# A change to a kernel

A Trainium2 kernel in raw Bass. Each change is traced through the code before it is run; then its result is given, and at the end why.

## The inputs

The reference program's inputs, by name, type and shape:

~~~text
L0_attn_x: float32 [16, 256, 128]
L0_attn_W: float32 [128, 512]
L0_attn_b: float32 [512]
L0_attn_input_bias: float32 [128]
L0_attn_scale: float32 [128]
L0_ffn_rW1: float32 [64, 128]
L0_ffn_rb1: float32 [64]
L0_ffn_ln_g: float32 [64]
L0_ffn_ln_b: float32 [64]
L0_ffn_rW2: float32 [8, 64]
L0_ffn_rb2: float32 [8]
L0_ffn_qW: float32 [8, 128, 128]
L0_ffn_qb: float32 [8, 128]
L0_ffn_kW: float32 [8, 128, 128]
L0_ffn_kb: float32 [8, 128]
L0_ffn_vW: float32 [8, 128, 128]
L0_ffn_vb: float32 [8, 128]
L0_ffn_oW: float32 [8, 128, 128]
L0_ffn_ob: float32 [8, 128]
~~~

## The kernel

This version passes the check below. Parts that the changes do not touch are left out, as marked.

~~~python
import concourse.bass as bass
from concourse import mybir
from contextlib import ExitStack
fp32 = mybir.dt.float32
bf16 = mybir.dt.bfloat16
u32 = mybir.dt.uint32
ALU = mybir.AluOpType
ACT = mybir.ActivationFunctionType
AX = mybir.AxisListType
B, T, D = 16, 256, 128
TILES = B * T // 128
NE, H, DH = 8, 16, 8
R = D // 2
PAIRS = H // 2
UNITS = 2 * PAIRS
CAP = 10.0
SCALE = float(DH) ** -0.5
NSMALL = 11
TOP_STEPS = 7
LAST = B * PAIRS - 1
def xlstm_moe_attention(nc, x, W, b4, ib, scale, rW1, rb1, ln_g, ln_b, rW2, rb2,
                        qW, qb, kW, kb, vW, vb, oW, ob, out):
    ctx = ExitStack()
    with ctx:
        def sb(name, shape, dt=fp32):
            return ctx.enter_context(nc.sbuf_tensor(name, shape, dt))
        def ps(name, shape):
            return ctx.enter_context(nc.psum_tensor(name, shape, fp32))
        def sem(name):
            return ctx.enter_context(nc.semaphore(name))
        w_gates = sb("w_gates", [128, 4 * D])
# ... lines 32 to 36 left out
        rw1 = sb("rw1", [128, R])
        rw2 = sb("rw2", [2 * R, 2 * NE])
        rb1_bc = sb("rb1_bc", [128, R])
# ... lines 40 to 42 left out
        q_w = sb("q_w", [128, H * NE * DH])
        k_w = sb("k_w", [128, H * NE * DH])
        v_w = sb("v_w", [128, H * NE * DH])
        o_w = sb("o_w", [128, PAIRS * D])
# ... lines 47 to 49 left out
        ob_w = sb("ob_w", [128, D])
        ident = sb("ident", [128, 128])
        expand = sb("expand", [128, 2 * 128], bf16)
# ... lines 53 to 57 left out
        mask = sb("mask", [128, B * 2 * T], bf16)
# ... lines 59 to 62 left out
        x_n = sb("x_n", [128, T])
        x_nT = sb("x_nT", [128, T])
# ... lines 65 to 86 left out
        x_n2 = sb("x_n2", [128, T])
        x_hT = sb("x_hT", [128, T])
        hr = sb("hr", [128, 2 * R])
# ... lines 90 to 94 left out
        hr_b = sb("hr_b", [128, 2 * R])
        hr_T = sb("hr_T", [128, 128])
# ... lines 97 to 103 left out
        goh = sb("goh", [128, 2 * 128])
        ohT = sb("ohT", [128, T], bf16)
        g_T = sb("g_T", [128, T])
        g_cur = sb("g_cur", [128, T])
        x_cur = sb("x_cur", [128, T])
# ... lines 109 to 111 left out
        prob = [sb(f"prob{i}", [128, 1024]) for i in range(8)]
        probT = [sb(f"probT{i}", [128, 1024]) for i in range(4)]
# ... lines 114 to 116 left out
        o_m = sb("o_m", [128, 2 * T])
        o_sum = sb("o_sum", [128, PAIRS * T])
        ps_s = [ps(f"ps_s{i}", [128, 1024]) for i in range(2)]
        ps_t = [ps(f"ps_t{i}", [128, 512]) for i in range(2)]
        ps_v = ps("ps_v", [128, 512])
        ps_m = ps("ps_m", [128, 512])
        names = """x_in x_first x_next w_in w_first w_small kb_ready zero ident_ready consts b_ready tail_zero expand_ready
        stats1 mv1_ready ve1_ready rs1_ready xn_ready xn_ps xnT_ready fi_ps th_ready ei_ready oz_ps oz_ready
        sfa_ready sf_ready m_ready n_ready nm_ready dn_ready rdn_ready ez_ready c_ready h_ready
        h_ps ssq_ready htok_ready ms_ready rms_ready h3_ready x1_ready stats2 mv2_ready ve2_ready rs2_ready xn2_ready
# ... lines 127 to 132 left out
        def seq(tab, g, per):
            return tab[:, bass.ds(g * per, per)]
        def bc(ap, n):
            return ap.rearrange("p (a o) -> p a o", o=1).to_broadcast([ap.shape[0], ap.shape[1], n])
        def tile2(ap):
            return ap.rearrange("p (a b) -> p a b", a=2)
        def over_tiles(ap):
            return ap.rearrange("p (o r) -> p o r", o=1).to_broadcast([128, 2, ap.shape[1]])
        def exists(n):
            return not isinstance(n, int) or 0 <= n <= LAST
# ... lines 143 to 171 left out
        def _(pool):
# ... lines 173 to 208 left out
            def cycle(b, p, q2, q1, q0):
                n = PAIRS * b + p
                if q2 is not None and p == 0:
                    rsqrt(rms, ms, "ms_ready", "rms_ready", q2)
                if q2 is not None and p == 1:
                    rsqrt(rs2, ve2, "ve2_ready", "rs2_ready", q2)
                if q0 is not None and p == 2:
                    rsqrt(rs1, ve1, "ve1_ready", "rs1_ready", q0)
                if q2 is not None and p == 6:
                    pool.wait_ge(s["v_ps"], n + 2)
                    pool.wait_ge(s["xhT_ready"], q2 + 1)
                if exists(n - 4):
                    summed(n - 4, (p - 4) % PAIRS, b if p >= 4 else b - 1)
                if q2 is not None and p == 6:
                    tokens_in(q2)
                if q2 is not None and p == 3:
                    rsqrt(rs3, ve3, "ve3_ready", "rs3_ready", q2)
                if q1 is not None and p == 4:
                    input_times_z(q1)
                if exists(n - 1):
                    scaled(n - 1, (p - 1) % PAIRS, 0)
                    scaled(n - 1, (p - 1) % PAIRS, 1)
# ... lines 231 to 259 left out
        def _(act):
# ... lines 261 to 266 left out
            act.mul(b_ti[:, :], b_ti[:, :], 1.0 / CAP).then_inc(s["b_ready"], 1)
            act.mul(b_no[:, :], b_gates[:, 2:3], -1.0).then_inc(s["b_ready"], 1)
            act.wait_ge(s["b_ready"], 3)
            def normed_t(q):
                act.wait_ge(s["xn_ps"], q + 1)
                act.activation(x_nT[:, :], ps_v[:, 0:T], ACT.Copy).then_inc(s["xnT_ready"], 1)
            def forget_input(q):
                act.wait_ge(s["fi_ps"], q + 1)
                act.activation(e_f[:, :], ps_m[:, 0:T], ACT.Exp, bias=b_gates[:, 1:2])
                act.activation(th_i[:, :], ps_m[:, T:2 * T], ACT.Tanh, bias=b_ti[:, 0:1],
                               scale=1.0 / CAP).then_inc(s["th_ready"], 1)
# ... lines 278 to 280 left out
            def output_z(q, bank=ps_m):
                act.wait_ge(s["oz_ps"], q + 1)
                act.activation(g_o[:, :], bank[:, 0:T], ACT.Exp, bias=b_no[:, 0:1], scale=-1.0)
                act.activation(g_z[:, :], bank[:, T:2 * T], ACT.Tanh, bias=b_gates[:, 3:4]).then_inc(s["oz_ready"], 1)
            def hidden_tokens(q, bank=ps_m):
                act.wait_ge(s["h_ps"], q + 1)
                for j in range(2):
                    act.activation(sq[:, j * 128:(j + 1) * 128], bank[:, j * 128:(j + 1) * 128], ACT.Square,
                                   accum_out=ssq[:, j:j + 1]).then_inc(s["ssq_ready"], 1)
                act.activation(h_tok[:, :], bank[:, 0:T], ACT.Copy).then_inc(s["htok_ready"], 1)
            def routed_t(q):
                act.wait_ge(s["xn2_ps"], q + 1)
                act.activation(x_hT[:, :], ps_v[:, 0:T], ACT.Copy).then_inc(s["xhT_ready"], 1)
            def router_hidden_t(q):
                act.wait_ge(s["hrT_ps"], q + 1)
                act.activation(hr_T[:, :], ps_v[:, 0:128], ACT.Relu).then_inc(s["hrT_ready"], 1)
            def gate_exp(q):
                act.wait_ge(s["diff_ready"], q + 1)
                act.activation(ediff[:, :], diff[:, :], ACT.Exp).then_inc(s["ediff_ready"], 1)
            def choices_t(q):
                act.wait_ge(s["goh_ps"], q + 1)
                act.activation(ohT[:, :], ps_m[:, 0:T], ACT.Copy).then_inc(s["ohT_ready"], 1)
                if not (isinstance(q, int) and q == 0):
                    act.wait_ge(s["gcur_ready"], q)
                act.activation(g_T[:, :], ps_m[:, 0:T], ACT.Copy).then_inc(s["gT_ready"], 1)
            def k_evac(n, p):
                act.wait_ge(s["q_ready"], n + 1)
                act.activation(k_m[p % 2][:, :], ps_m[:, T:2 * T], ACT.Identity, bias=k_b[:, p:p + 1],
                               scale=SCALE).then_inc(s["k_ready"], 1)
            def exp(n, p, r, c):
                u = 2 * (p % 4) + r
                if c == 0:
                    act.wait_ge(s["negmax_ready"], 2 * n + r + 1)
                act.activation(prob[u][:, c * T:(c + 1) * T], ps_s[r][:, c * T:(c + 1) * T], ACT.Exp,
                               bias=negmax[:, u * 4 + c:u * 4 + c + 1],
                               accum_out=den[:, u * 4 + c:u * 4 + c + 1]).then_inc(s["probs_ready"], 1)
            def to_sbuf(n, p, r, h):
                act.wait_ge(s["pT_ps"], 4 * n + 2 * r + h + 1)
                act.activation(probT[2 * (p % 2) + r][:, h * 512:(h + 1) * 512], ps_t[h][:, :], ACT.Copy).then_inc(s["pT_ready"], 1)
            def cycle(b, p, q2, q1, q0):
                n = PAIRS * b + p
                late = isinstance(n, int) and n in (1, 2)
                if q1 is not None and p == 1 and not late:
                    normed_t(q1)
                if q2 is not None and p == 2 and not late:
                    routed_t(q2)
                if q1 is not None and p == 3:
                    input_exp(q1)
                if q2 is not None and p == 4:
                    router_hidden_t(q2)
                if q2 is not None and p == 5:
                    gate_exp(q2)
                exp(n, p, 0, 0)
                exp(n, p, 0, 1)
                if late and p == 1:
                    normed_t(q1)
                if late and p == 2:
                    routed_t(q2)
                if exists(n - 2):
                    to_sbuf(n - 2, (p - 2) % PAIRS, 0, 0)
                    to_sbuf(n - 2, (p - 2) % PAIRS, 0, 1)
                if exists(n + 1):
                    k_evac(n + 1, (p + 1) % PAIRS)
                exp(n, p, 0, 2)
                exp(n, p, 0, 3)
                for c in range(4):
                    exp(n, p, 1, c)
                if q1 is not None and p == 1:
                    forget_input(q1)
                if q1 is not None and p == 2:
                    output_z(q1)
                if q2 is not None and p == 6:
                    choices_t(q2)
                if q1 is not None and p == 7:
                    hidden_tokens(q1)
                if exists(n - 2):
                    to_sbuf(n - 2, (p - 2) % PAIRS, 1, 0)
                    to_sbuf(n - 2, (p - 2) % PAIRS, 1, 1)
            normed_t(0)
            forget_input(0)
            input_exp(0)
            output_z(0, ps_s[0])
            normed_t(1)
            act.wait_ge(s["sf_ready"], 4)
            forget_input(1)
            act.wait_ge(s["n_ready"], 1)
# ... lines 367 to 370 left out
            hidden_tokens(0, ps_s[1])
            act.wait_ge(s["w_small"], 16 * NSMALL)
            act.mul(k_b[:, :], k_b[:, :], SCALE).then_inc(s["kb_ready"], 1)
            routed_t(0)
            router_hidden_t(0)
            gate_exp(0)
            act.wait_ge(s["kb_ready"], 1)
            act.wait_ge(s["qk_ps"], 1)
            act.activation(k_m[0][:, :], ps_s[0][:, T:2 * T], ACT.Identity, bias=k_b[:, 0:1],
                           scale=SCALE).then_inc(s["k_ready"], 1)
            choices_t(0)
            hidden_tokens(1, ps_t[0])
            for p in range(PAIRS):
                cycle(0, p, 1, 2, 3)
# ... lines 385 to 398 left out
        def _(dve):
# ... lines 400 to 474 left out
                for j in range(2):
                    dve.tensor_scalar(x_n2[:, j * D:(j + 1) * D], x_tiles(q)[j], mv2[:, 2 * j:2 * j + 1],
                                      rs2[:, j:j + 1], ALU.subtract, ALU.mult).then_inc(s["xn2_ready"], 1)
            def router_hidden(q):
                dve.wait_ge(s["hr_ps"], q + 1)
                dve.tensor_tensor(tile2(hr[:, :]), tile2(ps_v[:, 0:2 * R]), over_tiles(rb1_bc[:, :]),
                                  ALU.add).then_inc(s["hr_ready"], 1)
            def router_moments(q):
                dve.wait_ge(s["hr_ready"], q + 1)
                moments(st3, mv3, ve3, [hr[:, j * R:(j + 1) * R] for j in range(2)], "stats3", "mv3_ready", "ve3_ready", q)
# ... lines 485 to 494 left out
            def logits(q):
                dve.wait_ge(s["lg_ps"], q + 1)
                dve.tensor_tensor(tile2(lg[:, :]), tile2(ps_m[:, 0:2 * NE]), over_tiles(rb2_bc[:, :]),
                                  ALU.add).then_inc(s["lg_ready"], 1)
# ... lines 499 to 533 left out
                assert steps[0] == TOP_STEPS
                dve.tensor_tensor(tile2(goh[:, :])[:, :, 2 * NE:3 * NE], tile2(g_e[:, 0:2 * NE]), tile2(g_e[:, 2 * NE:4 * NE]),
                                  ALU.add).then_inc(s["goh_ready"], 1)
            def masks(q):
                dve.wait_ge(s["mask_ps"], q + 1)
                dve.tensor_scalar(seq(mask, q, 2 * T), ps_v[:, :], 1.0, None, ALU.mult).then_inc(s["mask_ready"], 1)
            def q_evac(n, p, b, bank=ps_m):
                if p == 0:
                    dve.wait_ge(s["mask_ready"], b + 1)
                dve.wait_ge(s["qk_ps"], n + 1)
                qp = bank[:, 0:T].rearrange("p (o t) -> p o t", o=1).to_broadcast([128, 2, T])
                dve.scalar_tensor_tensor(tile2(q_m[p % 2][:, :]), qp, q_b[:, p:p + 1], tile2(seq(mask, b, 2 * T)),
                                         ALU.add, ALU.mult).then_inc(s["q_ready"], 1)
            def v_evac(n, p, bank=ps_v):
                dve.wait_ge(s["v_ps"], n + 1)
                dve.tensor_tensor(tile2(v_m[p][:, :]), tile2(bank[:, 0:2 * 128]),
                                  over_tiles(v_b[:, p * 128:(p + 1) * 128]), ALU.add).then_inc(s["v_ready"], 1)
# ... lines 551 to 572 left out
            def cycle(b, p, q2, q1, q0):
# ... lines 574 to 582 left out
                    masks(q2)
                maxes(n, p, 1)
                if exists(n + 1):
                    q_evac(n + 1, (p + 1) % PAIRS, b if p + 1 < PAIRS else b + 1)
                if q1 is not None and p == 7:
                    hidden(q1)
                if exists(n + 1):
                    v_evac(n + 1, (p + 1) % PAIRS)
                if q2 is not None and p == 0:
                    residual(q2)
                if q2 is not None and p == 1:
# ... lines 594 to 657 left out
            normed_mid(0)
            scans(1)
            stabilized(1)
            router_hidden(0)
            router_moments(0)
            router_weighted(0)
            denominators(1)
# ... lines 665 to 699 left out
        def _(pe):
            pe.wait_ge(s["ident_ready"], 1)
            pe.wait_ge(s["w_first"], 16 * 3)
            def transpose2(bank, src, done):
                for j in range(2):
                    last = pe.transpose(bank[:, j * 128:(j + 1) * 128], src[:, j * 128:(j + 1) * 128], ident[:, :])
                last.then_inc(s[done], 1)
            def normed_t(q):
                pe.wait_ge(s["xn_ready"], 2 * q + 2)
                transpose2(ps_v, x_n, "xn_ps")
            def forget_input(q):
                pe.wait_ge(s["xnT_ready"], q + 1)
                pe.matmul(ps_m[:, 0:T], w_gates[:, D:2 * D], x_nT[:, :], start=True, stop=True)
                pe.matmul(ps_m[:, T:2 * T], w_gates[:, 0:D], x_nT[:, :], start=True, stop=True).then_inc(s["fi_ps"], 1)
            def output_z(q, bank=ps_m):
                pe.matmul(bank[:, 0:T], w_gates[:, 2 * D:3 * D], x_nT[:, :], start=True, stop=True)
                pe.matmul(bank[:, T:2 * T], w_gates[:, 3 * D:4 * D], x_nT[:, :], start=True, stop=True).then_inc(s["oz_ps"], 1)
            def hidden_t(q, bank=ps_m):
                pe.wait_ge(s["h_ready"], q + 1)
                transpose2(bank, hid, "h_ps")
            def routed_t(q):
                pe.wait_ge(s["xn2_ready"], 2 * q + 2)
                transpose2(ps_v, x_n2, "xn2_ps")
            def router_hidden(q):
                pe.wait_ge(s["xhT_ready"], q + 1)
                for j in range(2):
                    last = pe.matmul(ps_v[:, j * R:(j + 1) * R], x_hT[:, j * 128:(j + 1) * 128], rw1[:, :], start=True, stop=True)
                last.then_inc(s["hr_ps"], 1)
            def router_hidden_t(q):
                pe.wait_ge(s["hrb_ready"], 2 * q + 2)
                pe.transpose(ps_v[:, 0:128], hr_b[:, :], ident[:, :]).then_inc(s["hrT_ps"], 1)
            def logits(q):
                pe.wait_ge(s["hrT_ready"], q + 1)
                pe.matmul(ps_m[:, 0:2 * NE], hr_T[:, :], rw2[:, :], start=True, stop=True).then_inc(s["lg_ps"], 1)
            def choices_t(q):
                pe.wait_ge(s["goh_ready"], q + 1)
                transpose2(ps_m, goh, "goh_ps")
            def masks(q):
                pe.wait_ge(s["ohT_ready"], q + 1)
                for r in range(2):
                    last = pe.matmul(ps_v[:, r * T:(r + 1) * T], expand[:, r * 128:(r + 1) * 128], ohT[:, :],
                                     start=True, stop=True)
                last.then_inc(s["mask_ps"], 1)
            def qk_proj(p, bank=ps_m):
                pe.matmul(bank[:, 0:T], q_w[:, p * 128:(p + 1) * 128], x_cur[:, :], start=True, stop=True)
                pe.matmul(bank[:, T:2 * T], k_w[:, p * 128:(p + 1) * 128], x_cur[:, :], start=True,
                          stop=True).then_inc(s["qk_ps"], 1)
            def v_proj(p, bank=ps_v):
                for c in range(2):
                    last = pe.matmul(bank[:, c * 128:(c + 1) * 128], x_cur[:, c * 128:(c + 1) * 128],
                                     v_w[:, p * 128:(p + 1) * 128], start=True, stop=True)
                last.then_inc(s["v_ps"], 1)
            def scores(n, p):
                pe.wait_ge(s["k_ready"], n + 1)
                for r in range(2):
                    if exists(n - 1):
                        pe.wait_ge(s["probs_ready"], 4 * (2 * (n - 1) + r + 1))
                    for j in range(2):
                        for h in range(2):
                            last = pe.matmul(ps_s[r][:, h * 512 + j * T:h * 512 + (j + 1) * T],
                                             q_m[p % 2][64 * h:64 * h + 64, r * T + j * 128:r * T + (j + 1) * 128],
                                             k_m[p % 2][64 * h:64 * h + 64, :], start=True, stop=True)
                    last.then_inc(s["scores_ready"], 1)
            def to_keys(n, p, r):
                for h in range(2):
                    pe.wait_ge(s["scaled_ready"], 4 * n + 2 * r + h + 1)
                    if r == 1 or exists(n - 1):
                        pe.wait_ge(s["pT_ready"], 4 * n + 2 * r + h - 1)
                    for j in range(2):
                        for c in range(2):
                            last = pe.transpose(ps_t[h][:, c * T + j * 128:c * T + (j + 1) * 128],
                                                prob[2 * (p % 4) + r][:, h * 512 + j * T + c * 128:h * 512 + j * T + (c + 1) * 128],
                                                ident[:, :])
                    last.then_inc(s["pT_ps"], 1)
            def values(n, p, v_done):
                pe.wait_ge(s["v_ready"], v_done)
                for r in range(2):
                    pe.wait_ge(s["pT_ready"], 4 * n + 2 * r + 2)
                    for c in range(2):
                        for h in range(2):
                            last = pe.matmul(ps_v[64 * h:64 * h + 64, r * T:(r + 1) * T],
                                             v_m[p][:, c * 128 + 64 * h:c * 128 + 64 * h + 64],
                                             probT[2 * (p % 2) + r][:, h * 512 + c * T:h * 512 + (c + 1) * T],
                                             start=(c == 0), stop=(c == 1))
                last.then_inc(s["pv_ps"], 1)
            def project_gates(b):
                pe.wait_ge(s["gcur_ready"], b + 1)
                for half in range(2):
                    pe.matmul(ps_m[:, half * 128:(half + 1) * 128], g_cur[:, half * 128:(half + 1) * 128], ob_w[:, :],
                              start=(half == 0), stop=False, skip_group_check=True)
            def project_pairs(b, pairs):
                pe.wait_ge(s["osum_ready"], PAIRS * b + pairs[-1] + 1)
                for p in pairs:
                    for half in range(2):
                        last = pe.matmul(ps_m[:, half * 128:(half + 1) * 128],
                                         o_sum[:, p * T + half * 128:p * T + (half + 1) * 128],
                                         o_w[:, p * D:(p + 1) * D], start=False,
                                         stop=(p == PAIRS - 1), skip_group_check=True)
                if pairs[-1] == PAIRS - 1:
                    last.then_inc(s["out_ps"], 1)
            def project(b):
# ... lines 801 to 803 left out
            def ps_m_free(b, p, q2, q1):
                if p == 0 and q2 is not None:
                    pe.wait_ge(s["htok_ready"], q2 + 1)
                if p == 2 and q1 is not None:
                    pe.wait_ge(s["th_ready"], q1 + 1)
                if p == 3 and q1 is not None:
                    pe.wait_ge(s["oz_ready"], q1 + 1)
                if p == 4 and not (isinstance(b, int) and b == 0):
                    pe.wait_ge(s["y_ready"], b)
                if p == 5 and q2 is not None:
                    pe.wait_ge(s["lg_ready"], q2 + 1)
                if p == 7 and q2 is not None:
                    pe.wait_ge(s["gT_ready"], q2 + 1)
            def ps_v_emptied(n):
                if exists(n - 4):
                    pe.wait_ge(s["om_ready"], n - 3)
                else:
                    pe.wait_ge(s["v_ready"], n + 1)
            def ps_v_free(p, q2, q1):
                if p == 1 and q1 is not None:
                    pe.wait_ge(s["xnT_ready"], q1 + 1)
                if p == 2 and q2 is not None:
                    pe.wait_ge(s["xhT_ready"], q2 + 1)
                if p == 3 and q2 is not None:
                    pe.wait_ge(s["hr_ready"], q2 + 1)
                if p == 4 and q2 is not None:
                    pe.wait_ge(s["hrT_ready"], q2 + 1)
                if p == 7 and q2 is not None:
                    pe.wait_ge(s["mask_ready"], q2 + 1)
            def cycle(b, p, q2, q1, q0):
                n = PAIRS * b + p
                final = isinstance(n, int) and n == LAST
                scores(n, p)
                if p in (1, 2, 3, 4, 7):
                    ps_v_emptied(n)
                if q1 is not None and p == 1:
                    normed_t(q1)
                if q2 is not None and p == 2:
                    routed_t(q2)
                if q2 is not None and p == 3:
                    router_hidden(q2)
                if q2 is not None and p == 4:
                    router_hidden_t(q2)
                if q2 is not None and p == 7:
                    masks(q2)
                if exists(n + 1):
                    ps_m_free(b, p, q2, q1)
                    if p == PAIRS - 1:
                        pe.wait_ge(s["xcur_ready"], b + 2)
                    qk_proj((p + 1) % PAIRS)
                if exists(n - 2):
                    to_keys(n - 2, (p - 2) % PAIRS, 0)
                if p not in (1, 2, 3, 4, 7):
                    ps_v_emptied(n)
                if exists(n + 1):
                    ps_v_free(p, q2, q1)
                    v_proj((p + 1) % PAIRS)
                if final:
                    project_gates(b)
                    project_pairs(b, range(PAIRS - 4))
                if exists(n - 2):
                    to_keys(n - 2, (p - 2) % PAIRS, 1)
                if exists(n + 1):
                    pe.wait_ge(s["k_ready"], n + 2)
                if q1 is not None and p == 1:
                    forget_input(q1)
                if q1 is not None and p == 2:
                    output_z(q1)
                if p == 3 and exists(n - PAIRS):
                    project(b - 1)
                if q2 is not None and p == 4:
                    logits(q2)
                if q2 is not None and p == 6:
                    choices_t(q2)
                if q1 is not None and p == 7:
                    hidden_t(q1)
                if exists(n - 3):
                    values(n - 3, (p - 3) % PAIRS, n + 2 if exists(n + 1) else n + 1)
            normed_t(0)
            forget_input(0)
            output_z(0, ps_s[0])
            normed_t(1)
            pe.wait_ge(s["th_ready"], 1)
            forget_input(1)
            output_z(1, ps_s[0][:, 512:1024])
            hidden_t(0, ps_s[1])
            pe.wait_ge(s["w_small"], 16 * NSMALL)
            routed_t(0)
            router_hidden(0)
            pe.wait_ge(s["hr_ready"], 1)
            router_hidden_t(0)
            pe.wait_ge(s["th_ready"], 2)
            logits(0)
            pe.wait_ge(s["w_in"], 16 * 5)
            pe.wait_ge(s["xcur_ready"], 1)
            pe.wait_ge(s["oz_ready"], 1)
            qk_proj(0, ps_s[0])
            v_proj(0, ps_t[1])
            pe.wait_ge(s["lg_ready"], 1)
            choices_t(0)
            pe.wait_ge(s["expand_ready"], 2)
            pe.wait_ge(s["hrT_ready"], 1)
            masks(0)
# ... lines 907 to 918 left out
                cycle(B - 2, p, B - 1, None, None)
            for p in range(PAIRS):
                cycle(B - 1, p, None, None, None)
            to_keys(LAST - 1, PAIRS - 2, 0)
            to_keys(LAST - 1, PAIRS - 2, 1)
            pe.wait_ge(s["om_ready"], LAST - 2)
            values(LAST - 2, PAIRS - 3, LAST + 1)
            to_keys(LAST, PAIRS - 1, 0)
            project_pairs(B - 1, range(PAIRS - 4, PAIRS - 3))
            to_keys(LAST, PAIRS - 1, 1)
            pe.wait_ge(s["om_ready"], LAST - 1)
            values(LAST - 1, PAIRS - 2, LAST + 1)
            project_pairs(B - 1, range(PAIRS - 3, PAIRS - 2))
            pe.wait_ge(s["om_ready"], LAST)
            values(LAST, PAIRS - 1, LAST + 1)
            project_pairs(B - 1, range(PAIRS - 2, PAIRS - 1))
            pe.wait_ge(s["om_ready"], LAST + 1)
            for r in range(2):
                for half in range(2):
                    last = pe.matmul(ps_m[:, half * 128:(half + 1) * 128],
                                     o_m[:, r * T + half * 128:r * T + (half + 1) * 128],
                                     o_w[:, (PAIRS - 1) * D:PAIRS * D], start=False, stop=(r == 1),
                                     skip_group_check=True)
            last.then_inc(s["out_ps"], 1)
def kernel(**inputs):
    import numpy as np
# ... lines 945 to 963 left out
    args = [nc.dram_tensor("in_" + k, v.shape, mybir.dt.from_np(v.dtype), kind="ExternalInput").ap()
            for k, v in arrays.items()]
    out = nc.dram_tensor("out_0", (B, T, D), fp32, kind="ExternalOutput").ap()
# ... lines 967 to 970 left out
~~~

## The check

Each version is built for the chip and then run in the instruction-level simulator with its race detector on. The run must end, and the outputs must be finite and agree with the reference within bounds. A version can fail by a data race, a semaphore race, a deadlock, NaN or inf, wrong values, a read of memory that it has not written, or a refusal by the build. The simulator fills memory that was never written with NaN and refuses most reads of bytes that still belong to an earlier tile.

## Change 1, to the kernel above

~~~diff
--- before.py
+++ after.py
@@ -120,6 +120,7 @@
         ps_t = [ps(f"ps_t{i}", [128, 512]) for i in range(2)]
         ps_v = ps("ps_v", [128, 512])
         ps_m = ps("ps_m", [128, 512])
+        small_m = ps_m[:, 0:T]
         names = """x_in x_first x_next w_in w_first w_small kb_ready zero ident_ready consts b_ready tail_zero expand_ready
         stats1 mv1_ready ve1_ready rs1_ready xn_ready xn_ps xnT_ready fi_ps th_ready ei_ready oz_ps oz_ready
         sfa_ready sf_ready m_ready n_ready nm_ready dn_ready rdn_ready ez_ready c_ready h_ready
@@ -215,7 +216,7 @@
                 if q0 is not None and p == 2:
                     rsqrt(rs1, ve1, "ve1_ready", "rs1_ready", q0)
                 if q2 is not None and p == 6:
-                    pool.wait_ge(s["v_ps"], n + 2)
+                    pool.wait_ge(s["qk_ps"], n + 2)
                     pool.wait_ge(s["xhT_ready"], q2 + 1)
                 if exists(n - 4):
                     summed(n - 4, (p - 4) % PAIRS, b if p >= 4 else b - 1)
@@ -267,9 +268,9 @@
             act.mul(b_ti[:, :], b_ti[:, :], 1.0 / CAP).then_inc(s["b_ready"], 1)
             act.mul(b_no[:, :], b_gates[:, 2:3], -1.0).then_inc(s["b_ready"], 1)
             act.wait_ge(s["b_ready"], 3)
-            def normed_t(q):
+            def normed_t(q, bank=small_m):
                 act.wait_ge(s["xn_ps"], q + 1)
-                act.activation(x_nT[:, :], ps_v[:, 0:T], ACT.Copy).then_inc(s["xnT_ready"], 1)
+                act.activation(x_nT[:, :], bank[:, 0:T], ACT.Copy).then_inc(s["xnT_ready"], 1)
             def forget_input(q):
                 act.wait_ge(s["fi_ps"], q + 1)
                 act.activation(e_f[:, :], ps_m[:, 0:T], ACT.Exp, bias=b_gates[:, 1:2])
@@ -288,21 +289,21 @@
                     act.activation(sq[:, j * 128:(j + 1) * 128], bank[:, j * 128:(j + 1) * 128], ACT.Square,
                                    accum_out=ssq[:, j:j + 1]).then_inc(s["ssq_ready"], 1)
                 act.activation(h_tok[:, :], bank[:, 0:T], ACT.Copy).then_inc(s["htok_ready"], 1)
-            def routed_t(q):
+            def routed_t(q, bank=small_m):
                 act.wait_ge(s["xn2_ps"], q + 1)
-                act.activation(x_hT[:, :], ps_v[:, 0:T], ACT.Copy).then_inc(s["xhT_ready"], 1)
-            def router_hidden_t(q):
+                act.activation(x_hT[:, :], bank[:, 0:T], ACT.Copy).then_inc(s["xhT_ready"], 1)
+            def router_hidden_t(q, bank=small_m):
                 act.wait_ge(s["hrT_ps"], q + 1)
-                act.activation(hr_T[:, :], ps_v[:, 0:128], ACT.Relu).then_inc(s["hrT_ready"], 1)
+                act.activation(hr_T[:, :], bank[:, 0:128], ACT.Relu).then_inc(s["hrT_ready"], 1)
             def gate_exp(q):
                 act.wait_ge(s["diff_ready"], q + 1)
                 act.activation(ediff[:, :], diff[:, :], ACT.Exp).then_inc(s["ediff_ready"], 1)
-            def choices_t(q):
+            def choices_t(q, bank=small_m):
                 act.wait_ge(s["goh_ps"], q + 1)
-                act.activation(ohT[:, :], ps_m[:, 0:T], ACT.Copy).then_inc(s["ohT_ready"], 1)
+                act.activation(ohT[:, :], bank[:, 0:T], ACT.Copy).then_inc(s["ohT_ready"], 1)
                 if not (isinstance(q, int) and q == 0):
                     act.wait_ge(s["gcur_ready"], q)
-                act.activation(g_T[:, :], ps_m[:, 0:T], ACT.Copy).then_inc(s["gT_ready"], 1)
+                act.activation(g_T[:, :], bank[:, 0:T], ACT.Copy).then_inc(s["gT_ready"], 1)
             def k_evac(n, p):
                 act.wait_ge(s["q_ready"], n + 1)
                 act.activation(k_m[p % 2][:, :], ps_m[:, T:2 * T], ACT.Identity, bias=k_b[:, p:p + 1],
@@ -314,12 +315,13 @@
                 act.activation(prob[u][:, c * T:(c + 1) * T], ps_s[r][:, c * T:(c + 1) * T], ACT.Exp,
                                bias=negmax[:, u * 4 + c:u * 4 + c + 1],
                                accum_out=den[:, u * 4 + c:u * 4 + c + 1]).then_inc(s["probs_ready"], 1)
-            def to_sbuf(n, p, r, h):
-                act.wait_ge(s["pT_ps"], 4 * n + 2 * r + h + 1)
-                act.activation(probT[2 * (p % 2) + r][:, h * 512:(h + 1) * 512], ps_t[h][:, :], ACT.Copy).then_inc(s["pT_ready"], 1)
+            def to_sbuf(n, p, r, o):
+                act.wait_ge(s["pT_ps"], 4 * n + 2 * r + 2)
+                dst = probT[2 * (p % 2) + r][:, :].rearrange("p (i o q) -> p o i q", o=2, q=64)[:, o]
+                act.activation(dst, ps_t[o][:, :].rearrange("p (i q) -> p i q", q=64), ACT.Copy).then_inc(s["pT_ready"], 1)
             def cycle(b, p, q2, q1, q0):
                 n = PAIRS * b + p
-                late = isinstance(n, int) and n in (1, 2)
+                late = isinstance(n, int) and n in (1, 2) or p == 6
                 if q1 is not None and p == 1 and not late:
                     normed_t(q1)
                 if q2 is not None and p == 2 and not late:
@@ -336,31 +338,31 @@
                     normed_t(q1)
                 if late and p == 2:
                     routed_t(q2)
+                if q2 is not None and p == 6:
+                    choices_t(q2)
                 if exists(n - 2):
                     to_sbuf(n - 2, (p - 2) % PAIRS, 0, 0)
                     to_sbuf(n - 2, (p - 2) % PAIRS, 0, 1)
+                exp(n, p, 0, 2)
+                exp(n, p, 0, 3)
                 if exists(n + 1):
                     k_evac(n + 1, (p + 1) % PAIRS)
-                exp(n, p, 0, 2)
-                exp(n, p, 0, 3)
                 for c in range(4):
                     exp(n, p, 1, c)
                 if q1 is not None and p == 1:
                     forget_input(q1)
                 if q1 is not None and p == 2:
                     output_z(q1)
-                if q2 is not None and p == 6:
-                    choices_t(q2)
                 if q1 is not None and p == 7:
                     hidden_tokens(q1)
                 if exists(n - 2):
                     to_sbuf(n - 2, (p - 2) % PAIRS, 1, 0)
                     to_sbuf(n - 2, (p - 2) % PAIRS, 1, 1)
-            normed_t(0)
+            normed_t(0, ps_v)
             forget_input(0)
             input_exp(0)
             output_z(0, ps_s[0])
-            normed_t(1)
+            normed_t(1, ps_v)
             act.wait_ge(s["sf_ready"], 4)
             forget_input(1)
             act.wait_ge(s["n_ready"], 1)
@@ -371,14 +373,14 @@
             hidden_tokens(0, ps_s[1])
             act.wait_ge(s["w_small"], 16 * NSMALL)
             act.mul(k_b[:, :], k_b[:, :], SCALE).then_inc(s["kb_ready"], 1)
-            routed_t(0)
-            router_hidden_t(0)
+            routed_t(0, ps_v)
+            router_hidden_t(0, ps_v)
             gate_exp(0)
             act.wait_ge(s["kb_ready"], 1)
             act.wait_ge(s["qk_ps"], 1)
             act.activation(k_m[0][:, :], ps_s[0][:, T:2 * T], ACT.Identity, bias=k_b[:, 0:1],
                            scale=SCALE).then_inc(s["k_ready"], 1)
-            choices_t(0)
+            choices_t(0, ps_v)
             hidden_tokens(1, ps_t[0])
             for p in range(PAIRS):
                 cycle(0, p, 1, 2, 3)
@@ -475,9 +477,9 @@
                 for j in range(2):
                     dve.tensor_scalar(x_n2[:, j * D:(j + 1) * D], x_tiles(q)[j], mv2[:, 2 * j:2 * j + 1],
                                       rs2[:, j:j + 1], ALU.subtract, ALU.mult).then_inc(s["xn2_ready"], 1)
-            def router_hidden(q):
+            def router_hidden(q, bank=small_m):
                 dve.wait_ge(s["hr_ps"], q + 1)
-                dve.tensor_tensor(tile2(hr[:, :]), tile2(ps_v[:, 0:2 * R]), over_tiles(rb1_bc[:, :]),
+                dve.tensor_tensor(tile2(hr[:, :]), tile2(bank[:, 0:2 * R]), over_tiles(rb1_bc[:, :]),
                                   ALU.add).then_inc(s["hr_ready"], 1)
             def router_moments(q):
                 dve.wait_ge(s["hr_ready"], q + 1)
@@ -534,9 +536,9 @@
                 assert steps[0] == TOP_STEPS
                 dve.tensor_tensor(tile2(goh[:, :])[:, :, 2 * NE:3 * NE], tile2(g_e[:, 0:2 * NE]), tile2(g_e[:, 2 * NE:4 * NE]),
                                   ALU.add).then_inc(s["goh_ready"], 1)
-            def masks(q):
+            def masks(q, bank=ps_m):
                 dve.wait_ge(s["mask_ps"], q + 1)
-                dve.tensor_scalar(seq(mask, q, 2 * T), ps_v[:, :], 1.0, None, ALU.mult).then_inc(s["mask_ready"], 1)
+                dve.tensor_scalar(seq(mask, q, 2 * T), bank[:, :], 1.0, None, ALU.mult).then_inc(s["mask_ready"], 1)
             def q_evac(n, p, b, bank=ps_m):
                 if p == 0:
                     dve.wait_ge(s["mask_ready"], b + 1)
@@ -583,11 +585,10 @@
                     masks(q2)
                 maxes(n, p, 1)
                 if exists(n + 1):
+                    v_evac(n + 1, (p + 1) % PAIRS)
                     q_evac(n + 1, (p + 1) % PAIRS, b if p + 1 < PAIRS else b + 1)
                 if q1 is not None and p == 7:
                     hidden(q1)
-                if exists(n + 1):
-                    v_evac(n + 1, (p + 1) % PAIRS)
                 if q2 is not None and p == 0:
                     residual(q2)
                 if q2 is not None and p == 1:
@@ -658,7 +659,7 @@
             normed_mid(0)
             scans(1)
             stabilized(1)
-            router_hidden(0)
+            router_hidden(0, ps_v)
             router_moments(0)
             router_weighted(0)
             denominators(1)
@@ -700,81 +701,90 @@
         def _(pe):
             pe.wait_ge(s["ident_ready"], 1)
             pe.wait_ge(s["w_first"], 16 * 3)
+            HALVES = (0, 64)
+            def product(dst, left, right, start=True, stop=True):
+                for o in HALVES:
+                    last = pe.matmul(dst[o:o + 64, :], left[:, o:o + 64], right, start=start, stop=stop,
+                                     skip_group_check=not (start and stop))
+                return last
             def transpose2(bank, src, done):
                 for j in range(2):
-                    last = pe.transpose(bank[:, j * 128:(j + 1) * 128], src[:, j * 128:(j + 1) * 128], ident[:, :])
+                    last = product(bank[:, j * 128:(j + 1) * 128], src[:, j * 128:(j + 1) * 128], ident[:, :])
                 last.then_inc(s[done], 1)
-            def normed_t(q):
+            def normed_t(q, bank=small_m):
                 pe.wait_ge(s["xn_ready"], 2 * q + 2)
-                transpose2(ps_v, x_n, "xn_ps")
+                transpose2(bank, x_n, "xn_ps")
             def forget_input(q):
                 pe.wait_ge(s["xnT_ready"], q + 1)
-                pe.matmul(ps_m[:, 0:T], w_gates[:, D:2 * D], x_nT[:, :], start=True, stop=True)
-                pe.matmul(ps_m[:, T:2 * T], w_gates[:, 0:D], x_nT[:, :], start=True, stop=True).then_inc(s["fi_ps"], 1)
+                product(ps_m[:, 0:T], w_gates[:, D:2 * D], x_nT[:, :])
+                product(ps_m[:, T:2 * T], w_gates[:, 0:D], x_nT[:, :]).then_inc(s["fi_ps"], 1)
             def output_z(q, bank=ps_m):
-                pe.matmul(bank[:, 0:T], w_gates[:, 2 * D:3 * D], x_nT[:, :], start=True, stop=True)
-                pe.matmul(bank[:, T:2 * T], w_gates[:, 3 * D:4 * D], x_nT[:, :], start=True, stop=True).then_inc(s["oz_ps"], 1)
+                product(bank[:, 0:T], w_gates[:, 2 * D:3 * D], x_nT[:, :])
+                product(bank[:, T:2 * T], w_gates[:, 3 * D:4 * D], x_nT[:, :]).then_inc(s["oz_ps"], 1)
             def hidden_t(q, bank=ps_m):
                 pe.wait_ge(s["h_ready"], q + 1)
                 transpose2(bank, hid, "h_ps")
-            def routed_t(q):
+            def routed_t(q, bank=small_m):
                 pe.wait_ge(s["xn2_ready"], 2 * q + 2)
-                transpose2(ps_v, x_n2, "xn2_ps")
-            def router_hidden(q):
+                transpose2(bank, x_n2, "xn2_ps")
+            def router_hidden(q, bank=small_m):
                 pe.wait_ge(s["xhT_ready"], q + 1)
                 for j in range(2):
-                    last = pe.matmul(ps_v[:, j * R:(j + 1) * R], x_hT[:, j * 128:(j + 1) * 128], rw1[:, :], start=True, stop=True)
+                    last = product(bank[:, j * R:(j + 1) * R], x_hT[:, j * 128:(j + 1) * 128], rw1[:, :])
                 last.then_inc(s["hr_ps"], 1)
-            def router_hidden_t(q):
+            def router_hidden_t(q, bank=small_m):
                 pe.wait_ge(s["hrb_ready"], 2 * q + 2)
-                pe.transpose(ps_v[:, 0:128], hr_b[:, :], ident[:, :]).then_inc(s["hrT_ps"], 1)
+                product(bank[:, 0:128], hr_b[:, :], ident[:, :]).then_inc(s["hrT_ps"], 1)
             def logits(q):
                 pe.wait_ge(s["hrT_ready"], q + 1)
-                pe.matmul(ps_m[:, 0:2 * NE], hr_T[:, :], rw2[:, :], start=True, stop=True).then_inc(s["lg_ps"], 1)
-            def choices_t(q):
+                product(ps_m[:, 0:2 * NE], hr_T[:, :], rw2[:, :]).then_inc(s["lg_ps"], 1)
+            def choices_t(q, bank=small_m):
                 pe.wait_ge(s["goh_ready"], q + 1)
-                transpose2(ps_m, goh, "goh_ps")
-            def masks(q):
+                transpose2(bank, goh, "goh_ps")
+            def masks(q, bank=ps_m):
                 pe.wait_ge(s["ohT_ready"], q + 1)
                 for r in range(2):
-                    last = pe.matmul(ps_v[:, r * T:(r + 1) * T], expand[:, r * 128:(r + 1) * 128], ohT[:, :],
-                                     start=True, stop=True)
+                    last = product(bank[:, r * T:(r + 1) * T], expand[:, r * 128:(r + 1) * 128], ohT[:, :])
                 last.then_inc(s["mask_ps"], 1)
             def qk_proj(p, bank=ps_m):
-                pe.matmul(bank[:, 0:T], q_w[:, p * 128:(p + 1) * 128], x_cur[:, :], start=True, stop=True)
-                pe.matmul(bank[:, T:2 * T], k_w[:, p * 128:(p + 1) * 128], x_cur[:, :], start=True,
-                          stop=True).then_inc(s["qk_ps"], 1)
+                product(bank[:, 0:T], q_w[:, p * 128:(p + 1) * 128], x_cur[:, :])
+                product(bank[:, T:2 * T], k_w[:, p * 128:(p + 1) * 128], x_cur[:, :]).then_inc(s["qk_ps"], 1)
             def v_proj(p, bank=ps_v):
                 for c in range(2):
-                    last = pe.matmul(bank[:, c * 128:(c + 1) * 128], x_cur[:, c * 128:(c + 1) * 128],
-                                     v_w[:, p * 128:(p + 1) * 128], start=True, stop=True)
+                    last = product(bank[:, c * 128:(c + 1) * 128], x_cur[:, c * 128:(c + 1) * 128],
+                                   v_w[:, p * 128:(p + 1) * 128])
                 last.then_inc(s["v_ps"], 1)
             def scores(n, p):
                 pe.wait_ge(s["k_ready"], n + 1)
                 for r in range(2):
                     if exists(n - 1):
                         pe.wait_ge(s["probs_ready"], 4 * (2 * (n - 1) + r + 1))
+                    if r == 1 and exists(n - 2):
+                        keys_wait(n - 2, 0)
                     for j in range(2):
                         for h in range(2):
                             last = pe.matmul(ps_s[r][:, h * 512 + j * T:h * 512 + (j + 1) * T],
                                              q_m[p % 2][64 * h:64 * h + 64, r * T + j * 128:r * T + (j + 1) * 128],
                                              k_m[p % 2][64 * h:64 * h + 64, :], start=True, stop=True)
                     last.then_inc(s["scores_ready"], 1)
+            def keys_wait(n, r):
+                pe.wait_ge(s["scaled_ready"], 4 * n + 2 * r + 2)
+                if r == 1 or exists(n - 1):
+                    pe.wait_ge(s["pT_ready"], 4 * n + 2 * r)
             def to_keys(n, p, r):
-                for h in range(2):
-                    pe.wait_ge(s["scaled_ready"], 4 * n + 2 * r + h + 1)
-                    if r == 1 or exists(n - 1):
-                        pe.wait_ge(s["pT_ready"], 4 * n + 2 * r + h - 1)
-                    for j in range(2):
-                        for c in range(2):
-                            last = pe.transpose(ps_t[h][:, c * T + j * 128:c * T + (j + 1) * 128],
-                                                prob[2 * (p % 4) + r][:, h * 512 + j * T + c * 128:h * 512 + j * T + (c + 1) * 128],
-                                                ident[:, :])
-                    last.then_inc(s["pT_ps"], 1)
+                for i in range(8):
+                    h, c, j = i // 4, i // 2 % 2, i % 2
+                    for o in HALVES:
+                        last = pe.transpose(ps_t[o // 64][:, i * 64:(i + 1) * 64],
+                                            prob[2 * (p % 4) + r][o:o + 64, h * 512 + j * T + c * 128:h * 512 + j * T + (c + 1) * 128],
+                                            ident[o:o + 64, o:o + 64])
+                last.then_inc(s["pT_ps"], 2)
             def values(n, p, v_done):
                 pe.wait_ge(s["v_ready"], v_done)
                 for r in range(2):
                     pe.wait_ge(s["pT_ready"], 4 * n + 2 * r + 2)
+                    if r == 1 and exists(n + 1):
+                        keys_wait(n + 1, 1)
                     for c in range(2):
                         for h in range(2):
                             last = pe.matmul(ps_v[64 * h:64 * h + 64, r * T:(r + 1) * T],
@@ -785,16 +795,15 @@
             def project_gates(b):
                 pe.wait_ge(s["gcur_ready"], b + 1)
                 for half in range(2):
-                    pe.matmul(ps_m[:, half * 128:(half + 1) * 128], g_cur[:, half * 128:(half + 1) * 128], ob_w[:, :],
-                              start=(half == 0), stop=False, skip_group_check=True)
+                    product(ps_m[:, half * 128:(half + 1) * 128], g_cur[:, half * 128:(half + 1) * 128], ob_w[:, :],
+                            start=(half == 0), stop=False)
             def project_pairs(b, pairs):
                 pe.wait_ge(s["osum_ready"], PAIRS * b + pairs[-1] + 1)
                 for p in pairs:
                     for half in range(2):
-                        last = pe.matmul(ps_m[:, half * 128:(half + 1) * 128],
-                                         o_sum[:, p * T + half * 128:p * T + (half + 1) * 128],
-                                         o_w[:, p * D:(p + 1) * D], start=False,
-                                         stop=(p == PAIRS - 1), skip_group_check=True)
+                        last = product(ps_m[:, half * 128:(half + 1) * 128],
+                                       o_sum[:, p * T + half * 128:p * T + (half + 1) * 128],
+                                       o_w[:, p * D:(p + 1) * D], start=False, stop=(p == PAIRS - 1))
                 if pairs[-1] == PAIRS - 1:
                     last.then_inc(s["out_ps"], 1)
             def project(b):
@@ -813,13 +822,13 @@
                 if p == 5 and q2 is not None:
                     pe.wait_ge(s["lg_ready"], q2 + 1)
                 if p == 7 and q2 is not None:
-                    pe.wait_ge(s["gT_ready"], q2 + 1)
+                    pe.wait_ge(s["mask_ready"], q2 + 1)
             def ps_v_emptied(n):
                 if exists(n - 4):
                     pe.wait_ge(s["om_ready"], n - 3)
                 else:
                     pe.wait_ge(s["v_ready"], n + 1)
-            def ps_v_free(p, q2, q1):
+            def small_m_free(p, q2, q1):
                 if p == 1 and q1 is not None:
                     pe.wait_ge(s["xnT_ready"], q1 + 1)
                 if p == 2 and q2 is not None:
@@ -828,14 +837,16 @@
                     pe.wait_ge(s["hr_ready"], q2 + 1)
                 if p == 4 and q2 is not None:
                     pe.wait_ge(s["hrT_ready"], q2 + 1)
-                if p == 7 and q2 is not None:
-                    pe.wait_ge(s["mask_ready"], q2 + 1)
+                if p == 6 and q2 is not None:
+                    pe.wait_ge(s["gT_ready"], q2 + 1)
             def cycle(b, p, q2, q1, q0):
                 n = PAIRS * b + p
                 final = isinstance(n, int) and n == LAST
                 scores(n, p)
-                if p in (1, 2, 3, 4, 7):
-                    ps_v_emptied(n)
+                if exists(n - 2):
+                    to_keys(n - 2, (p - 2) % PAIRS, 0)
+                if exists(n + 1):
+                    ps_m_free(b, p, q2, q1)
                 if q1 is not None and p == 1:
                     normed_t(q1)
                 if q2 is not None and p == 2:
@@ -844,27 +855,26 @@
                     router_hidden(q2)
                 if q2 is not None and p == 4:
                     router_hidden_t(q2)
-                if q2 is not None and p == 7:
-                    masks(q2)
+                if q2 is not None and p == 6:
+                    choices_t(q2)
                 if exists(n + 1):
-                    ps_m_free(b, p, q2, q1)
                     if p == PAIRS - 1:
                         pe.wait_ge(s["xcur_ready"], b + 2)
+                    ps_v_emptied(n)
+                    v_proj((p + 1) % PAIRS)
+                    small_m_free(p, q2, q1)
                     qk_proj((p + 1) % PAIRS)
-                if exists(n - 2):
-                    to_keys(n - 2, (p - 2) % PAIRS, 0)
-                if p not in (1, 2, 3, 4, 7):
-                    ps_v_emptied(n)
-                if exists(n + 1):
-                    ps_v_free(p, q2, q1)
-                    v_proj((p + 1) % PAIRS)
                 if final:
                     project_gates(b)
                     project_pairs(b, range(PAIRS - 4))
-                if exists(n - 2):
-                    to_keys(n - 2, (p - 2) % PAIRS, 1)
-                if exists(n + 1):
+                if exists(n - 3):
+                    if final:
+                        ps_v_emptied(n)
+                    values(n - 3, (p - 3) % PAIRS, n + 2 if exists(n + 1) else n + 1)
+                if p == 3 or (q1 is not None and p in (1, 2, 7)) or (q2 is not None and p in (4, 6)):
                     pe.wait_ge(s["k_ready"], n + 2)
+                if isinstance(n, int) and n == 2:
+                    keys_wait(0, 1)
                 if q1 is not None and p == 1:
                     forget_input(q1)
                 if q1 is not None and p == 2:
@@ -874,24 +884,24 @@
                 if q2 is not None and p == 4:
                     logits(q2)
                 if q2 is not None and p == 6:
-                    choices_t(q2)
+                    masks(q2)
                 if q1 is not None and p == 7:
                     hidden_t(q1)
-                if exists(n - 3):
-                    values(n - 3, (p - 3) % PAIRS, n + 2 if exists(n + 1) else n + 1)
-            normed_t(0)
+                if exists(n - 2):
+                    to_keys(n - 2, (p - 2) % PAIRS, 1)
+            normed_t(0, ps_v)
             forget_input(0)
             output_z(0, ps_s[0])
-            normed_t(1)
+            normed_t(1, ps_v)
             pe.wait_ge(s["th_ready"], 1)
             forget_input(1)
             output_z(1, ps_s[0][:, 512:1024])
             hidden_t(0, ps_s[1])
             pe.wait_ge(s["w_small"], 16 * NSMALL)
-            routed_t(0)
-            router_hidden(0)
+            routed_t(0, ps_v)
+            router_hidden(0, ps_v)
             pe.wait_ge(s["hr_ready"], 1)
-            router_hidden_t(0)
+            router_hidden_t(0, ps_v)
             pe.wait_ge(s["th_ready"], 2)
             logits(0)
             pe.wait_ge(s["w_in"], 16 * 5)
@@ -900,7 +910,7 @@
             qk_proj(0, ps_s[0])
             v_proj(0, ps_t[1])
             pe.wait_ge(s["lg_ready"], 1)
-            choices_t(0)
+            choices_t(0, ps_v)
             pe.wait_ge(s["expand_ready"], 2)
             pe.wait_ge(s["hrT_ready"], 1)
             masks(0)
@@ -919,26 +929,27 @@
                 cycle(B - 2, p, B - 1, None, None)
             for p in range(PAIRS):
                 cycle(B - 1, p, None, None, None)
+            keys_wait(LAST - 1, 0)
+            project_pairs(B - 1, range(PAIRS - 4, PAIRS - 3))
             to_keys(LAST - 1, PAIRS - 2, 0)
-            to_keys(LAST - 1, PAIRS - 2, 1)
             pe.wait_ge(s["om_ready"], LAST - 2)
             values(LAST - 2, PAIRS - 3, LAST + 1)
+            to_keys(LAST - 1, PAIRS - 2, 1)
+            keys_wait(LAST, 0)
+            project_pairs(B - 1, range(PAIRS - 3, PAIRS - 2))
             to_keys(LAST, PAIRS - 1, 0)
-            project_pairs(B - 1, range(PAIRS - 4, PAIRS - 3))
-            to_keys(LAST, PAIRS - 1, 1)
             pe.wait_ge(s["om_ready"], LAST - 1)
             values(LAST - 1, PAIRS - 2, LAST + 1)
-            project_pairs(B - 1, range(PAIRS - 3, PAIRS - 2))
+            to_keys(LAST, PAIRS - 1, 1)
+            project_pairs(B - 1, range(PAIRS - 2, PAIRS - 1))
             pe.wait_ge(s["om_ready"], LAST)
             values(LAST, PAIRS - 1, LAST + 1)
-            project_pairs(B - 1, range(PAIRS - 2, PAIRS - 1))
             pe.wait_ge(s["om_ready"], LAST + 1)
             for r in range(2):
                 for half in range(2):
-                    last = pe.matmul(ps_m[:, half * 128:(half + 1) * 128],
-                                     o_m[:, r * T + half * 128:r * T + (half + 1) * 128],
-                                     o_w[:, (PAIRS - 1) * D:PAIRS * D], start=False, stop=(r == 1),
-                                     skip_group_check=True)
+                    last = product(ps_m[:, half * 128:(half + 1) * 128],
+                                   o_m[:, r * T + half * 128:r * T + (half + 1) * 128],
+                                   o_w[:, (PAIRS - 1) * D:PAIRS * D], start=False, stop=(r == 1))
             last.then_inc(s["out_ps"], 1)
 def kernel(**inputs):
     import numpy as np
~~~

### Trace

1. The diff, hunk by hunk.
 - `small_m = ps_m[:, 0:T]`: half of the ps_m bank, 256 fp32 columns.
 - pool: at p == 6 `v_ps` becomes `qk_ps`, still `n + 2`.
 - act: small evacuations take `bank=small_m`; `choices_t` moves before `to_sbuf`; `k_evac` moves after `exp(n, p, 0, 3)`; `to_sbuf` reads ps_t by partition half `o`; `late` gains p == 6; prologue calls pass `ps_v`.
 - dve: `router_hidden` and `masks` banks; `v_evac` before `q_evac`.
 - pe: `product` splits each matmul into two 64-column tiles; transposes become identity matmuls; `keys_wait` leaves `to_keys`; `to_keys` uses 64-row tiles and increments `pT_ps` by 2; `mask_ready` and `gT_ready` waits move; `values` precedes `to_keys(.., 1)`; the tail is reordered.

2. Does `product` compute the old result? `left[:, o:o + 64]` is stationary, K=128, M=64, and the result lands on partitions o..o+63. For x_n against `ident`, the result is x_n transposed, rows o..o+63. For `hr_b` and `rw2` the shapes are [128,128] and [128,16]. Two column tiles in one bank write disjoint quadrants, which the Trainium skill permits. Values agree.

3. Does the split spoil accumulation? `project_gates` has `start=(half == 0)`: o=0 clears quadrants 0-1 and o=64 clears quadrants 2-3 over the whole bank. Half 1, without start, finds clear bits and overwrites. The Trainium skill gives clearing per bank and written quadrants, so later `start=False` products add. In `product`, `skip_group_check` is set wherever start or stop is false. Sound.

4. Do the row tiles of `to_keys` share a bank? Output is `ps_t[o // 64][:, i * 64:(i + 1) * 64]`; input is prob rows o..o+63, identity `ident[o:o + 64, o:o + 64]`. Row tile 0 writes ps_t[0] and row tile 64 writes ps_t[1]; each tensor is one 2 KiB bank. The skill's hazard of two row tiles in one bank does not arise.

5. Does probT keep its layout? i = 4h + 2c + j. The view `"p (i o q) -> p o i q"` puts ps_t[o] column 64i+q at 128i+64o+q = 512h+256c+128j+64o+q. `values` reads `h * 512 + c * T`, the same index. Source and destination are [128,8,64]. No permutation is lost.

6. Counts: `last.then_inc(s["pT_ps"], 2)` gives 4n+2 after r=0 and 4n+4 after r=1; `to_sbuf` waits 4n+2r+2 for both halves. The last issued transpose carries it, and matmuls complete in order per the Trainium skill. The skill's overview states compute increments of 1; it shows no refusal of 2, so a small doubt remains.

7. Is every `to_keys` covered? For n=2, `scores(2)` at r=1 runs `keys_wait(0, 0)`: `scaled_ready` 2. r=1 of pair 0 has no `values(-1)`, and `if isinstance(n, int) and n == 2: keys_wait(0, 1)` supplies `scaled_ready` 4 and `pT_ready` 2. For n=20, `values(17)` runs `keys_wait(18, 1)`: 76 and 74. At n=127 `values(124)` covers 125; the tail then waits on (126,0), (126,1) in `values(125)`, (127,0), and (127,1) in `values(126)`. All are covered.

8. Can those waits block in a circle? At n=20, `pT_ready` 72 comes from `to_sbuf(17, .., 1)` at the end of ACT cycle 19, whose transposes PE issued in cycle 19. `pT_ready` 74 comes from ACT cycle 20, after `to_keys(18, .., 0)`. `scaled(18)` sits in pool cycle 19. The reciprocal feeding it is left out (`factors`), so its position is not guessed.

9. ps_v: v_proj(n+1) follows `om_ready >= n-3`; `values(n-3)` waits `v_ready` n+2. DVE runs `v_evac` first, but PE issues `v_proj` before `qk_proj`, so neither stalls the other. probT reuse: `to_sbuf(n-2)` waits transposes issued after `values(n-4)`; in the tail `to_keys(LAST, .., 0)` follows `values(LAST-2)`. Ordered.

10. ps_m at the cycle start: `scores` waits `k_ready` n+1, and `k_evac` waits `q_ready`, so both projections are evacuated. Late contents are closed by `ps_m_free`: th at 2, oz at 3, y at 4, lg at 5, mask at 7, htok at 0. The early small product is then closed by `small_m_free` before `qk_proj`: xnT, xhT, hr, hrT, gT. Late products at 1, 2, 3, 4, 6, 7 wait `k_ready` n+2. No bank overlap remains in a trip.

11. Prologue. `choices_t(0, ps_v)` follows `logits(0)`, which waited `hrT_ready` 1. `masks(0)` now writes ps_m after `lg_ready` 1. DVE's default is also ps_m. In cycle (0,0) `htok_ready` 2 follows the g_T copy on ACT's FIFO, closing ps_v before `v_proj(1)`. The mask read of ps_m relies on `v_ready` 1 following DVE `masks(0)`; that DVE order is left out, though the old v_proj(1) over the old mask bank was held by the same wait.

12. Does x_cur get overwritten early? `qk_ps` n+2 at p=6 follows the value projection on PE's in-order stream, so `tokens_in` runs after both reads. At p=7 `xcur_ready` b+2 precedes `v_proj` and `qk_proj`. Closed.

13. Deadlock at p=6: PE's `qk_proj` now waits `gT_ready` q2+1, ACT's g_T copy waits `gcur_ready` q2, and pool waits `qk_ps` n+2. If pool signals gcur only behind that wait, the three wait on each other. The writer of g_cur is left out. `project(b-1)` at p=3 reads g_cur(b-1), so the copy for b falls later than that; pool cycles 4 or 5 would be clear, and the final batch, with q2 None, also needs it, so it need not sit in the q2-only p=6 branch. Not closed, not shown.

14. PE's `choices_t` now waits `goh_ready` before `qk_proj` at p=6. If DVE's `gates` ran after `q_evac(n+1)` in p=6, that would also be a cycle. ACT's `gate_exp` is at the start of p=5, before its exps, which suits a DVE gates call in 5; the call is left out.

15. `late ... or p == 6` has no effect, since `late` is tested only at p 1 and 2. DVE's `masks(q2)` sits before `maxes(n, p, 1)`, with its condition left out; at p=7 it would meet a mask issued in PE cycle 6, and PE waits `mask_ready` only after `scores`.

16. Forecast: the printed lines show no fault. The riskiest new access is the small product in ps_m before `qk_proj`, closed by `small_m_free`. The main remaining risk is a deadlock at p=6 through the unseen g_cur or goh order. A pass is more likely.

Verdict before the run: it passes the check (chance of passing: 70 in 100).

### Result

The version passed the check.

## Why change 1 passed

A near version failed with a data race:

~~~text
PsumBankConflict: PSUM bank conflict (core 0): Activation READ(ps_m) and the earlier PE WRITE(ps_m) both use PSUM bank 7, partitions 0-31, and nothing orders them: the earlier instruction is PE instruction #15 and engine Activation is only synchronized with PE instructions through #8.
Prior Instruction I-2986 :  PE Matmult out=[dt.float32@ps_m_set+128:[[512, 64], [1, 128]]] in=[dt.float32@ident_set:[[128, 128], [1, 128]], dt.float32@x_n_set+128:[[256, 128], [1, 64]]] start_tensor_calc=True stop_tensor_calc=True tile_size=(128, 64) tile_position=(0, 0) 
[cut]
~~~

From that version to this one (the hunks that bear on the fault; 10 others are left out):

~~~diff
--- before.py
+++ after.py
@@ -269,7 +269,7 @@
             act.mul(b_no[:, :], b_gates[:, 2:3], -1.0).then_inc(s["b_ready"], 1)
             act.wait_ge(s["b_ready"], 3)
-            def normed_t(q):
+            def normed_t(q, bank=small_m):
                 act.wait_ge(s["xn_ps"], q + 1)
-                act.activation(x_nT[:, :], small_m, ACT.Copy).then_inc(s["xnT_ready"], 1)
+                act.activation(x_nT[:, :], bank[:, 0:T], ACT.Copy).then_inc(s["xnT_ready"], 1)
             def forget_input(q):
                 act.wait_ge(s["fi_ps"], q + 1)
@@ -359,9 +359,9 @@
                     to_sbuf(n - 2, (p - 2) % PAIRS, 1, 0)
                     to_sbuf(n - 2, (p - 2) % PAIRS, 1, 1)
-            normed_t(0)
+            normed_t(0, ps_v)
             forget_input(0)
             input_exp(0)
             output_z(0, ps_s[0])
-            normed_t(1)
+            normed_t(1, ps_v)
             act.wait_ge(s["sf_ready"], 4)
             forget_input(1)
@@ -712,7 +712,7 @@
                     last = product(bank[:, j * 128:(j + 1) * 128], src[:, j * 128:(j + 1) * 128], ident[:, :])
                 last.then_inc(s[done], 1)
-            def normed_t(q):
+            def normed_t(q, bank=small_m):
                 pe.wait_ge(s["xn_ready"], 2 * q + 2)
-                transpose2(small_m, x_n, "xn_ps")
+                transpose2(bank, x_n, "xn_ps")
             def forget_input(q):
                 pe.wait_ge(s["xnT_ready"], q + 1)
@@ -890,8 +890,8 @@
                 if exists(n - 2):
                     to_keys(n - 2, (p - 2) % PAIRS, 1)
-            normed_t(0)
+            normed_t(0, ps_v)
             forget_input(0)
             output_z(0, ps_s[0])
-            normed_t(1)
+            normed_t(1, ps_v)
             pe.wait_ge(s["th_ready"], 1)
             forget_input(1)
~~~

The easiest place to break is the start, where PE may run ahead of Activation. After `forget_input(0)` fills ps_m, PE issues `output_z(0, ps_s[0])` and `normed_t(1)`, which waits only for `xn_ready`. The wait for `th_ready` 1 comes after it.

The near version's prologue `normed_t` calls wrote `small_m`, which is ps_m. Its message fits by count: `normed_t(0)` makes 4 products, `forget_input(0)` makes 4 (#8, carrying `fi_ps`), `output_z(0)` makes 4, so #15 is the third product of `normed_t(1)`: columns from 128, partitions from 0, as the printed operands show. Activation knew PE only through #8, so its read is likely one of the two in `forget_input(0)`.

`normed_t(1, ps_v)` in both the PE and Activation prologues removes that. ps_v is free by then, because PE's `forget_input(0)` waited `xnT_ready` 1, which the copy out of ps_v raises. PE touches ps_m again only after `pe.wait_ge(s["th_ready"], 1)`. The original kernel was protected the same way: its `normed_t` always used ps_v.

In the cycles the default `small_m` is held by `k_ready` n+1, `ps_m_free` and `small_m_free`. The rule, that different engines' accesses to one PSUM bank and quadrant must be ordered, comes from the message and the Trainium skill alike.

The trace in hindsight. The forecast was right. Step 10 carries the steady-state argument for ps_m, and step 12 rightly closes the x_cur reuse through `qk_ps` n + 2. The gap is in step 11: it starts at `choices_t(0, ps_v)` and does not test `normed_t(1, ps_v)` against Activation's reads of ps_m in `forget_input(0)`, the place where the near version failed. Steps 8, 11, 13, 14 and 15 left doubts on lines left out. The pass settles those of deadlock for this build and simulator run, and shows that the checker accepts `last.then_inc(s["pT_ps"], 2)` of step 6; it settles neither on a chip (not run).

To carry over. When small products move into a PSUM bank that other work shares, check the prologue calls apart from the cycle: for each one, find the wait that orders it after the other engine's last read of that bank.
